# A change to a kernel

A Trainium2 kernel in raw Bass. Each change is traced through the code before it is run; then its result is given, and at the end why.

## The inputs

From the reference program:

~~~python
kernel_name = 'mk_dlrm_tower_d1_rec_r8_8ad175'
~~~

The reference program's inputs, by name, type and shape:

~~~text
dense_ctx: float32 [1024, 16]
ids: int32 [1024, 39]
tbl_0: float32 [12500, 16]
tbl_1: float32 [125000, 16]
tbl_2: float32 [125000, 16]
tbl_3: float32 [1250, 16]
tbl_4: float32 [1250, 16]
tbl_5: float32 [1250, 16]
tbl_6: float32 [1250, 16]
tbl_7: float32 [1250, 16]
tbl_8: float32 [12500, 16]
tbl_9: float32 [125000, 16]
tbl_10: float32 [12500, 16]
tbl_11: float32 [12500, 16]
tbl_12: float32 [1250, 16]
tbl_13: float32 [1000, 16]
tbl_14: float32 [1250, 16]
tbl_15: float32 [12500, 16]
tbl_16: float32 [12500, 16]
tbl_17: float32 [125000, 16]
tbl_18: float32 [125000, 16]
tbl_19: float32 [125000, 16]
tbl_20: float32 [1000, 16]
tbl_21: float32 [1000, 16]
tbl_22: float32 [125000, 16]
tbl_23: float32 [1250, 16]
tbl_24: float32 [125000, 16]
tbl_25: float32 [1000, 16]
tbl_26: float32 [12500, 16]
tbl_27: float32 [125000, 16]
tbl_28: float32 [125000, 16]
tbl_29: float32 [125000, 16]
tbl_30: float32 [125000, 16]
tbl_31: float32 [1250, 16]
tbl_32: float32 [1250, 16]
tbl_33: float32 [1250, 16]
tbl_34: float32 [1000, 16]
tbl_35: float32 [1250, 16]
tbl_36: float32 [1250, 16]
tbl_37: float32 [125000, 16]
tbl_38: float32 [125000, 16]
W_top1: float32 [400, 512]
b_top1: float32 [512]
W_top2: float32 [512, 256]
b_top2: float32 [256]
W_top3: float32 [256, 1]
L0_rec_f0: float32 [1521, 128]
L0_rec_f1: float32 [4992, 128]
L0_rec_f2: float32 [4992, 128]
~~~

## The kernel

This version passes the check below. Parts that the changes do not touch are left out, as marked.

~~~python
from contextlib import ExitStack
import concourse.bass as bass
from concourse import mybir
F32 = mybir.dt.float32
F32R = mybir.dt.float32r
I32 = mybir.dt.int32
ALU = mybir.AluOpType
ACT = mybir.ActivationFunctionType
AX = mybir.AxisListType
P = 128
B, NF, D = 1024, 39, 16
M = 128
BT = B // P
QG = 4
GB = P // QG
GN = GB * D
JT = GN // P
TB = P // D
TPB = QG * JT
NG = QG * BT
NT = TPB * BT
FC = NF + 1
SHIFTS = NF // 2 + 1
BLK = P // NF
KT = SHIFTS // BLK
FAR = BLK * KT
K0 = KT + 1
SEL = BLK * NF
ROW_PARTS = [(0, NF), (NF, NF), (2 * NF, NF), (SEL, P - SEL)]
EXTRA = P - SEL
FAR_TILES, FAR_FIELD = 4, NF - FAR
ROWS = [P - k if k < FAR_TILES else SEL for k in range(KT)]
FIRST_ROWS = [SEL] * KT + [2 * NF]
SPLIT = (1, 3)
COPIES = [2 if k in SPLIT else 1 for k in range(KT)]
LEFT_FIELD, LEFT_PARTNER, LEFT_RUNS = EXTRA, EXTRA + FAR, 4
LEFT_N = FAR_FIELD - LEFT_FIELD
LEFT_PAIRS = LEFT_RUNS * LEFT_N
# ... lines 39 to 46 stand in the diff
BANKS = 6
FUSED = (1, 3, 6, 9)
SCALED = tuple(c for c in range(CH) if c not in FUSED)
# ... lines 50 to 52 left out
PLACE = {c: 4 * i + (3 if i >= NSC // 2 else 0) for i, c in enumerate(SCALED)}
PLACES = 4 * NSC + 3
FUSE = {1: 1, 3: 5, 6: 9, 9: 14}
R0, R1 = 13, 17
NST = 17
# ... lines 58 to 90 stand in the diff
    return {u: n for n, u in enumerate(uses)}
def sum_bank_uses():
    uses = [("sum", 0)]
    for g in range(NG):
        bt, q = divmod(g, QG)
        if q and bt:
            uses.append(("l2", bt - 1, q - 1))
# ... lines 98 to 106 left out
def bank_uses():
    uses = []
# ... lines 109 to 117 left out
    bt, q = divmod(g, QG)
    return bt - 2 if q == 0 and bt >= 2 else None
RING_USE, READ_BY = ring_uses()
BANK_USES = bank_uses()
BANK = {u: n % BANKS for n, u in enumerate(BANK_USES)}
BANK_PREVIOUS = {u: BANK_USES[n - BANKS] for n, u in enumerate(BANK_USES) if n >= BANKS}
S_USE = small_bank_uses()
C_USE = sum_bank_uses()
# ... lines 126 to 139 stand in the diff
        def sb(name, shape, dt=F32):
            return ctx.enter_context(nc.sbuf_tensor(name, shape, dt))
        def ps(name, cols=512):
            return ctx.enter_context(nc.psum_tensor(name, [P, cols], F32))
        def sem(name):
            return ctx.enter_context(nc.semaphore(name))
        f1_high = sb("f1_high", [P, NF, M], F32R)
# ... lines 147 to 149 left out
        f0_left = sb("f0_left", [LEFT, M], F32R)
        w1_sb = sb("w1_sb", [P, 3, 512])
        w1_dense = sb("w1_dense", [P, 512])
        w2_sb = sb("w2_sb", [P, 4, 256])
        w3_sb = sb("w3_sb", [P, 2])
        b1_sb = sb("b1_sb", [P, 4])
        b2_sb = sb("b2_sb", [P, 2])
        ident = sb("ident", [P, P])
# ... lines 158 to 164 stand in the diff
        base = sb("base", [P, 2, GN])
        base_left, left_pairs = sb("base_left", [LEFT, GN]), sb("left_pairs", [LEFT, GN])
        left_x = sb("left_x", [LEFT, GN], F32R)
        shifted = sb("shifted", [P, KT - 1, GN])
        pairs = sb("pairs", [P, RING, GN])
        cur0_high = sb("cur0_high", [P, 2, GN], F32R)
# ... lines 171 to 176 left out
        G = sb("G", [P, 2 * FC * P])
# ... lines 178 to 180 left out
        left_f0 = G[0:LEFT, FC * P + (K0 + 1) * M:FC * P + (K0 + 3) * M].rearrange("p (i m) -> p i m", m=M)
        z0 = sb("z0", [P, 3 * P])
        z_dense = sb("z_dense", [P, B])
        h1 = sb("h1", [P, 4, P])
        h2 = sb("h2", [P, 2, P])
        y = h1[0:1, 0, :]
        z2 = h2[:, 0, :]
        y_col = block[:, 0:BT - 1]
# ... lines 189 to 196 stand in the diff
        f1_in, f1_high_ready, f1_ready = [sem(f"f1_in{i}") for i in range(3)], sem("f1_high_ready"), sem("f1_ready")
# ... lines 198 to 208 stand in the diff
        first_pairs, pairs_ready = sem("first_pairs"), sem("pairs_ready")
        cur0_summed, cur0_high_ready, cur0_ready = sem("cur0_summed"), sem("cur0_high_ready"), sem("cur0_ready")
        c_read = sem("c_read")
        y_filled, scaled, acc_steps = sem("y_filled"), sem("scaled"), sem("acc_steps")
        s_filled, s_read, block_made = sem("s_filled"), sem("s_read"), sem("block_made")
        g_read, half_ready = sem("g_read"), sem("half_ready")
        l2_filled = sem("l2_filled")
        last_read = sem("last_read")
        m1_filled, m2_filled, m3_filled, y_ready = sem("m1_filled"), sem("m2_filled"), sem("m3_filled"), sem("y_ready")
        t1_filled, t1_read, t2_filled, t2_read, t3_filled = (
            sem("t1_filled"), sem("t1_read"), sem("t2_filled"), sem("t2_read"), sem("t3_filled"))
# ... lines 220 to 223 left out
        FAR_RUNS = []
# ... lines 225 to 230 left out
        F0_EXT, F0_LOADS = 3, 2 * (2 * BLK - 1) + 2 + 2 * len(FAR_RUNS)
# ... lines 232 to 256 left out
        def load_left_f0(eng):
            for j in range(3):
                for r in range(LEFT_RUNS):
                    row = j * LEFT_PAIRS + r * LEFT_N
                    u, v = LEFT_FIELD, LEFT_PARTNER + r
                    eng.dma_start(left_f0[row:row + LEFT_N, 0, :], f0_rows(u, v, LEFT_N)).then_inc(left_f0_in, 16)
                    eng.dma_start(left_f0[row:row + LEFT_N, 1, :], f0_rows(v, u, LEFT_N)).then_inc(left_f0_in, 16)
        def y_bank(use):
            return Y[:, 512 * BANK[use]:512 * (BANK[use] + 1)]
        def bank(t, c):
            return y_bank(("chunk", t, c))
        def g_bank(n, r):
            if r < 2:
                return (S, C)[r][:]
# ... lines 271 to 340 stand in the diff
                    sp.dma_start(left_pairs[rows_j, :], left_pairs[0:LEFT_PAIRS, :]).then_inc(left_copied, 16)
                if g == 3:
                    sp.dma_start(f2_sb[:], f2.rearrange("(f g) m -> g f m", g=M)).then_inc(f2_in, 16)
                    sp.dma_start(w1_sb[:], w1[0:3 * P, :].rearrange("(k p) n -> p k n", p=P)).then_inc(mlp_in, 16)
                    sp.wait_ge(dense_zero, 2)
                    sp.dma_start(w1_dense[0:D, :], w1[3 * P:3 * P + D, :]).then_inc(mlp_in, 16)
                    sp.dma_start(w2_sb[:], w2.rearrange("(k p) n -> p k n", p=P)).then_inc(mlp_in, 16)
# ... lines 348 to 358 left out
            sp.wait_ge(y_out, 32)
        @blk.gpsimd
        def _(pool):
            pool.memset(ident[:], 0.0).then_inc(consts_made, 1)
            pool.memset(block[:], 1.0).then_inc(consts_made, 1)
            pool.wait_ge(consts_made, 2)
            pool.affine_select(out=ident[:], in_=ident[:], compare_op=ALU.not_equal, fill=1.0, base=0,
                               pattern=[[-1, P]], channel_multiplier=1).then_inc(consts_made, 1)
            pool.affine_select(out=block[:], in_=block[:], compare_op=ALU.is_ge, fill=0.0, base=0,
                               pattern=[[-D, TB]], channel_multiplier=1).then_inc(block_ready, 1)
# ... lines 369 to 389 stand in the diff
                if g >= 2:
                    pool.wait_ge(s_filled, S_USE["G", g - 2] + 1)
                for i in range(RB):
                    ins = pool.tensor_scalar(x_block[:, q % 2, :, i * FC:(i + 1) * FC], x_col[:, q, :, :],
                                             half_block[:, i:i + 1], None, ALU.mult)
                ins.then_inc(block_made, 1)
            def pair(g, k):
                z = RING_USE[g, k]
# ... lines 398 to 428 stand in the diff
            for g in range(NG):
                bt, q = divmod(g, QG)
                for j in range(JT):
                    t = JT * g + j
# ... lines 433 to 440 stand in the diff
                                left_products(g + 1)
                            elif ks[i] == "low":
                                left_low(g + 1)
# ... lines 444 to 451 stand in the diff
                        spread(g + 1)
        @blk.scalar
        def _(act):
            lo = 0
            for i, hi in enumerate(f1_cuts):
                act.dma_start(f1_raw[:, lo * M:hi * M].rearrange("p (f m) -> p f m", m=M),
                              f1.rearrange("(f g) m -> g f m", g=M)[:, lo:hi, :]).then_inc(f1_in[i], 16)
                lo = hi
            act.dma_start(dense_sb, dense.rearrange("(t p) c -> p t c", p=P)).then_inc(dense_in, 16)
            lo = 0
            for i, hi in enumerate(f1_cuts):
                act.wait_ge(f1_in[i], 16)
                act.activation(f1_high[:, lo:hi, :].rearrange("p f m -> p (f m)"), f1_raw[:, lo * M:hi * M],
                               ACT.Copy).then_inc(f1_high_ready, 1)
                lo = hi
            for h in range(2):
                act.wait_ge(dense_filled, h + 1)
                if h == 0:
# ... lines 470 to 499 stand in the diff
                               S[:, 0:JT * 2 * NF].rearrange("p (j f) -> p j f", j=JT)[:, :, 0:NF],
                               ACT.Copy).then_inc(s_read, 1)
            def split_cur0(g):
# ... lines 503 to 510 stand in the diff
                tiles = g_tiles(n)
                b0, nj = TB * (tiles[0] % TPB), len(tiles)
                to = g_half(tiles[0] // TPB)[:, :, b0:b0 + TB * nj].rearrange("p f (j r i) -> p r j i f", r=RT, i=RB)
                return act.activation(to[:, r, :, :, :],
                                      g_bank(n, r)[:, 0:nj * RB * FC].rearrange("p (j i f) -> p j i f", i=RB, f=FC),
                                      ACT.Copy)
            def read_g_banks(n):
                act.wait_ge(s_filled, S_USE["G", n] + 1)
# ... lines 519 to 522 left out
            def scale_chunk(t, c):
# ... lines 524 to 527 left out
                for i, f in enumerate(CH_F[c]):
                    ins = act.activation(scaled_x[:, :, PLACE[c] + i], where[:, i * M:(i + 1) * M], ACT.Copy,
                                         scale=x_col[:, t // JT % QG, t % JT, f:f + 1])
                ins.then_inc(scaled, 1)
            def relu1(bt, where, done):
                act.wait_ge(m1_filled, bt + 1)
                for m in range(4):
                    ins = act.activation(h1[:, m, :], where[:, m * P:(m + 1) * P], ACT.Relu, bias=b1_sb[:, m:m + 1])
                ins.then_inc(done, 1)
            def relu2(bt, where, done):
                act.wait_ge(m2_filled, bt + 1)
                for m in range(2):
                    ins = act.activation(h2[:, m, :], where[:, m * P:(m + 1) * P], ACT.Relu, bias=b2_sb[:, m:m + 1])
                ins.then_inc(done, 1)
            def read_y(bt, where, done):
# ... lines 543 to 553 stand in the diff
                    t = JT * g + j
                    with_mlp = mlp is not None and j == 0
                    for c in range(CH):
                        if c in SCALED:
                            scale_chunk(t, c)
# ... lines 559 to 571 stand in the diff
                        if g == NG - 1 and CH * j + c == AT_LAST_G - 2:
# ... lines 573 to 578 stand in the diff
            act.wait_ge(s_filled, S_USE["G", NG] + 1)
            read_g(NG, 0).then_inc(s_read, 1)
            read_g(NG, 2).then_inc(g_read, 1)
            relu2(BT - 2, late, last_read)
            read_y(BT - 2, late, last_read)
# ... lines 584 to 594 left out
        def _(dve):
# ... lines 596 to 604 left out
            for r, k, end in ((P, 0, FAR_TILES), (SEL, FAR_TILES, KT), (2 * NF, KT, K0)):
                dve.tensor_tensor(f0_sum[0:r, k:end, :], f0_sum[0:r, k:end, :], f0_mirror[0:r, k:end, :],
                                  ALU.add).then_inc(f0_ready, 1)
            lo = 0
            for i, hi in enumerate(f1_cuts):
                dve.wait_ge(f1_high_ready, i + 1)
                dve.tensor_tensor(f1_low[:, lo:hi, :].rearrange("p f m -> p (f m)"), f1_raw[:, lo * M:hi * M],
                                  f1_high[:, lo:hi, :].rearrange("p f m -> p (f m)").bitcast(F32),
# ... lines 613 to 644 stand in the diff
                                  ALU.subtract).then_inc(cur0_ready, 1)
                dve.tensor_reduce(z0[:, GB * g % (3 * P):GB * g % (3 * P) + GB],
                                  C[:].rearrange("p (b d) -> p b d", d=D), AX.X, ALU.add).then_inc(c_read, 1)
            def layer2_read(bt, part):
                z = z2
                dve.wait_ge(l2_filled, L2_PARTS * bt + part + 1)
                if part == 0:
                    dve.tensor_copy(z, C[:, 0:P]).then_inc(c_read, 1)
                else:
                    dve.wait_ge(c_read, C_USE["l2", bt, part])
                    dve.tensor_tensor(z, C[:, 0:P], z, ALU.add).then_inc(c_read, 1)
            def fuse(t, c):
                q, j = t // JT % QG, t % JT
                dve.wait_ge(y_filled, CH * t + c + 1)
                for i, f in enumerate(CH_F[c]):
# ... lines 660 to 666 left out
                    else:
# ... lines 668 to 672 left out
                        dve.scalar_tensor_tensor(to, src, x, acc, ALU.mult, ALU.add).then_inc(acc_steps, 1)
            def tile(t, g, q, j):
                n0 = NST * t
                fuse(t, FUSED[0])
# ... lines 677 to 683 stand in the diff
                dve.tensor_reduce(scaled_x[:, :, FIRST_SUM], scaled_x[:, :, 0:HALF],
                                  AX.X, ALU.add).then_inc(acc_steps, 1)
                fuse(t, FUSED[3])
                dve.wait_ge(scaled, NSC * t + NSC)
                dve.wait_ge(acc_steps, n0 + R1 - 1)
                if t >= CUR1_RING:
# ... lines 690 to 708 stand in the diff
            for r in (1, 3):
                dve.tensor_copy(last_b[:, r, :, :], g_bank(NG, r)[:, 0:RB * FC].rearrange("p (i f) -> p i f", f=FC))\
                   .then_inc(c_read if r == 1 else g_read, 1)
            dve.wait_ge(l2_filled, L2_PARTS * (BT - 1) + 1)
            dve.tensor_copy(z2, C[:, 0:P]).then_inc(c_read, 1)
        @blk.tensor
        def _(pe):
            pe.wait_ge(consts_made, 3)
            pe.wait_ge(dense_in, 16)
            for t in range(BT):
                ins = pe.matmul(Y[0:D, (4 + t // 4) * 512 + (t % 4) * P:(4 + t // 4) * 512 + (t % 4 + 1) * P],
                                dense_sb[:, t, :], ident[:], start=True, stop=True)
                if t % 4 == 3:
                    ins.then_inc(dense_filled, 1)
            def s_free(use):
                if S_BEFORE[use]:
                    pe.wait_ge(s_read, S_BEFORE[use])
                if X_BEFORE[use]:
# ... lines 727 to 745 stand in the diff
                ins.then_inc(s_filled, 1)
# ... lines 747 to 763 stand in the diff
            def bank_free(use):
                previous = BANK_PREVIOUS.get(use)
                if previous and previous[0] == "G":
                    _, n, r = previous
                    pe.wait_ge(g_read, 2 * n + r - 1)
                elif previous:
                    _, t, c = previous
# ... lines 771 to 774 left out
            def g_products(n):
# ... lines 776 to 780 left out
                tiles = g_tiles(n)
                pe.wait_ge(acc_steps, NST * (tiles[-1] + 1))
                pe.wait_ge(block_made, tiles[0] // JT + 1)
                for i, t in enumerate(tiles):
                    for r in (1, 2, 3, 0):
                        b = slice(r * RB * D, (r + 1) * RB * D)
                        ins = pe.matmul(g_bank(n, r)[:, i * RB * FC:(i + 1) * RB * FC], cur1[b, t % CUR1_RING, :],
                                        x_block[b, t // JT % 2, t % JT, :], start=True, stop=True)
                ins.then_inc(s_filled, 1)
            def layer2(bt, fs, first, end):
                half = g_half(bt)
                for f in fs:
                    ins = pe.matmul(C[:, 0:P], f2_sb[:, f, :], half[:, f, :], start=f == first, stop=f == end - 1)
                if fs[-1] == end - 1:
                    ins.then_inc(l2_filled, 1)
            def mlp1(bt, ms, where):
                cols = slice(P * bt, P * (bt + 1))
                for m in ms:
# ... lines 799 to 802 left out
                    ins = pe.matmul(where[:, w], w1_sb[:, 2, w], z2, start=False, stop=True)
                if ms[-1] == 3:
                    ins.then_inc(m1_filled, 1)
            def mlp2(where):
                for m in range(2):
                    for k in range(4):
                        ins = pe.matmul(where[:, m * P:(m + 1) * P], w2_sb[:, k, m * P:(m + 1) * P], h1[:, k, :],
                                        start=k == 0, stop=k == 3)
                ins.then_inc(m2_filled, 1)
            def mlp3(where):
                for k in range(2):
                    ins = pe.matmul(where[:, 0:1], h2[:, k, :], w3_sb[:, k:k + 1], start=k == 0, stop=k == 1)
                ins.then_inc(m3_filled, 1)
            def chunk(t, c):
                bank_free(("chunk", t, c))
                g, j = divmod(t, JT)
                lo, hi = CH_F[c][0], CH_F[c][-1] + 1
# ... lines 820 to 827 left out
            pe.wait_ge(dense_read, 2)
            pe.wait_ge(warm, 1)
# ... lines 830 to 849 stand in the diff
                    t = JT * g + j
                    if s == 0:
                        pe.wait_ge(cur0_ready, g + 1)
                        if g == QG + 1:
# ... lines 854 to 856 left out
                    if q and bt and s < len(L2_SLICES):
                        if s == 0:
                            pe.wait_ge(s_read, S_BEFORE["G", QG * bt - 1] + 1)
# ... lines 860 to 862 left out
                    if mlp is not None and j == 0:
# ... lines 864 to 868 left out
                            pe.wait_ge(c_read, C_USE["mlp", mlp, 1])
                            mlp2(C[:])
# ... lines 871 to 887 stand in the diff
                return pe.matmul(tail_bank(m), w[:, m * P:(m + 1) * P], z, start=start, stop=stop)
            def tail_first(m):
                tail1(m, w1_dense, z_dense[:, cols], True, False)
                tail1(m, w1_sb[:, 0, :], z0[:, P * (bt % 3):P * (bt % 3 + 1)], False, False)
            pe.wait_ge(g_read, 2 * NG)
            pe.wait_ge(c_read, C_USE["l2", BT - 2, L2_PARTS - 1] + 1)
# ... lines 894 to 946 left out
~~~

## The check

Each version is built for the chip and then run in the instruction-level simulator with its race detector on. The run must end, and the outputs must be finite and agree with the reference within bounds. A version can fail by a data race, a semaphore race, a deadlock, NaN or inf, wrong values, a read of memory that it has not written, or a refusal by the build. The simulator fills memory that was never written with NaN and refuses most reads of bytes that still belong to an earlier tile.

## Change 1, to the kernel above

~~~diff
--- before.py
+++ after.py
@@ -39,8 +39,9 @@
 LEFT = 3 * LEFT_PAIRS
 LEFT_COPIES = 2 * LEFT_RUNS + 4
 RING = 3
+FIRST = 2
 def ring_uses():
-    uses = [(0, k) for k in range(K0)] + [(g, k) for g in range(1, NG) for k in range(KT)]
+    uses = [(g, k) for g in range(NG) for k in range(K0 if g < FIRST else KT)]
     return {u: n for n, u in enumerate(uses)}, [K0 * g + k for g, k in uses]
 CH = 10
 CH_F = [range(4 * c, min(4 * c + 4, NF)) for c in range(CH)]
@@ -58,33 +59,40 @@
 SLOTS = JT * CH
 AT_SUM = [13 + 3 * k for k in range(K0)]
 AT_MLP2 = 5
-AT_X = (5, 15, 19, 23)
 AT_LEFT_HIGH = 24
 RT = 4
 RB = TB // RT
 AT_G, AT_LAST_G = CH + 2, SLOTS - 2
-CUR1_RING = JT + 2
+CUR1_RING = JT + 1
 AT_SCALARS = SLOTS - 1
 L2_PARTS = 3
 L2_F = NF // L2_PARTS
 L2_SLICES = [range(0, 4), range(4, 7), range(7, 10), range(10, 13)]
-EARLY = 16
-FIRST_EARLY = 4
-AHEAD = 10
+EARLY = 10
 LAST_FIELDS, WARM_PRODUCTS = 5, 22
 def g_tiles(n):
     if n < NG - 1:
         return range(JT * n, JT * (n + 1))
     return range(NT - JT, NT - 1) if n == NG - 1 else range(NT - 1, NT)
+def rows_in(bt):
+    return P - GB if bt == 0 else P
+def at_x(g):
+    bt, q = divmod(g, QG)
+    if g == 0:
+        return 0, (28, 30, 32, 34)
+    if q != 2 or bt + 1 == BT:
+        return None, ()
+    return bt + 1, (30, 32, 34, 36) if bt == 0 else (5, 15, 19, 23)
 def small_bank_uses():
-    uses = [("scalars", 0), ("scalars", 1)]
+    uses = [("scalars", 0)]
     for g in range(NG):
-        bt, q = divmod(g, QG)
-        for j in range(JT):
-            if g and j == AT_G // CH:
-                uses.append(("G", g - 1))
-            if q == 2 and bt + 1 < BT:
-                uses.append(("x", bt + 1, j))
+        bt, places = at_x(g)
+        events = [(s, ("x", bt, i)) for i, s in enumerate(places)]
+        if g:
+            events.append((AT_G, ("G", g - 1)))
+        uses += [u for _, u in sorted(events)]
+        if g == 0:
+            uses.append(("scalars", 1))
         if g + 2 < NG:
             uses.append(("scalars", g + 2))
     uses += [("G", NG - 1), ("G", NG)]
@@ -126,14 +134,14 @@
 X_BEFORE = {u: sum(v[0] == "x" and S_USE[v] < n for v in S_USE) for u, n in S_USE.items()}
 S_BEFORE = {u: n - X_BEFORE[u] for u, n in S_USE.items()}
 def gathers_in_tile(t):
-    if t < TPB - AHEAD:
-        n, tiles = NF - EARLY, TPB - AHEAD
-        return 1, range(EARLY + n * t // tiles, EARLY + n * (t + 1) // tiles)
-    step, u = divmod(t + AHEAD, TPB)
-    u, tiles = u - 2, TPB - 2
-    if step + 1 >= BT or u < 0:
-        return None
-    return step + 1, range(NF * u // tiles, NF * (u + 1) // tiles)
+    for bt in range(1, BT):
+        at = TPB * (bt - 1)
+        lo, hi = {1: (4, 10), 2: (11, at + 6)}.get(bt, (at - 8, at + 6))
+        if lo <= t < hi:
+            first = EARLY if bt == 1 else 0
+            n, u = NF - first, t - lo
+            return bt, range(first + n * u // (hi - lo), first + n * (u + 1) // (hi - lo))
+    return None
 def build(nc, dense, ids, tables, w1, b1, w2, b2, w3, f0, f1, f2, out):
     ctx = ExitStack()
     with ctx:
@@ -158,7 +166,8 @@
         block = sb("block", [P, TB])
         half_block = sb("half_block", [P, RB])
         warm_mark = sb("warm_mark", [1, 2])
-        ids_sb = sb("ids_sb", [P, BT, NF], I32)
+        ids_first, ids_rest = sb("ids_first", [GB, NF], I32), sb("ids_rest", [P - GB, NF], I32)
+        ids_sb = sb("ids_sb", [P, BT - 1, NF], I32)
         rows = sb("rows", [P, NF * D])
         rows_seq = sb("rows_seq", [P, D, P])
         x_seq = sb("x_seq", [P, 2, P, D])
@@ -189,8 +198,9 @@
         Y = ps("Y", BANKS * 512)
         S = ps("S")
         C = ps("C")
-        ids_in = sem("ids_in")
-        gathered, last_gathered = sem("gathered"), sem("last_gathered")
+        ids_first_in, ids_rest_in, ids_in = sem("ids_first_in"), sem("ids_rest_in"), sem("ids_in")
+        gathered, first_gathered, last_gathered = sem("gathered"), sem("first_gathered"), sem("last_gathered")
+        rest_gathered = sem("rest_gathered")
         consts_made, block_ready, ones_set = sem("consts_made"), sem("block_ready"), sem("ones_set")
         mirror_zero, f0_in, f0_ready = sem("mirror_zero"), sem("f0_in"), sem("f0_ready")
         f0_extended, warm = sem("f0_extended"), sem("warm")
@@ -198,11 +208,11 @@
         f2_in, dense_in, mlp_in = sem("f2_in"), sem("dense_in"), sem("mlp_in")
         dense_zero = sem("dense_zero")
         dense_filled, dense_read = sem("dense_filled"), sem("dense_read")
-        first_filled, first_read, rest_read = sem("first_filled"), sem("first_read"), sem("rest_read")
+        first_filled, first_read = sem("first_filled"), sem("first_read")
         first_rows, rows_taken, x_read = sem("first_rows"), sem("rows_taken"), sem("x_read")
         based = [sem("based_even"), sem("based_odd")]
         copied = [sem(f"copied{k}") for k in range(1, KT)]
-        pool_copied = sem("pool_copied")
+        far_copied = sem("far_copied")
         left_f0_in, left_f0_ready = sem("left_f0_in"), sem("left_f0_ready")
         left_copied, left_made, left_high_ready = sem("left_copied"), sem("left_made"), sem("left_high_ready")
         left_low_ready = sem("left_low_ready")
@@ -271,70 +281,88 @@
             return y_bank(("G", n, r)) if n < NG else bank(NT - 1, CH - 4 + r)
         def x_cols(bt, q):
             return x_seq[:, bt % 2, :, :].rearrange("p b d -> p (b d)")[:, GN * q:GN * (q + 1)]
+        def first_x(h):
+            n = D // 2
+            return (x_seq[:, 0, 0:GB, n * h:n * (h + 1)],
+                    Y[:, 512 * h:512 * h + n * GB].rearrange("p (d b) -> p b d", d=n))
         def g_half(bt):
             return G[:, (bt % 2) * (FC * P):(bt % 2 + 1) * (FC * P)].rearrange("p (f b) -> p f b", b=P)
         late = y_bank(("G", NG - 1, 3))
         def tail_bank(m):
             return (y_bank(("G", NG - 1, 2)), bank(NT - 1, 6), bank(NT - 1, 7), late)[m][:, 0:P]
         by_dim = rows[:].rearrange("p (f d) -> p d f", d=D)
-        def row_part(lo, n, f=0):
-            return rows_seq[:, :, lo + f:lo + n], by_dim[:, :, f:n]
+        def row_part(lo, n, f=0, rows_n=P):
+            return rows_seq[0:rows_n, :, lo + f:lo + n], by_dim[0:rows_n, :, f:n]
         FIRST_STEPS = len(ROW_PARTS) + 3
         def base_copy(eng, g, j):
             off = -KT * j % NF
             eng.dma_start(base[j * NF:(j + 1) * NF, g % 2, :], x_cols(*divmod(g, QG))[off:off + NF, :])\
                .then_inc(based[g % 2], 16)
-        POOL_COPY, POOL_COPIES = KT - 1, 3
         def shift_copy(eng, g, k):
-            done = pool_copied if g == 0 and k == POOL_COPY else copied[k - 1]
             cols = x_cols(*divmod(g, QG))
-            r = FIRST_ROWS[k] if g == 0 or k in SPLIT else ROWS[k]
-            eng.dma_start(shifted[0:r, k - 1, :], cols[k:k + r, :]).then_inc(done, 16)
-            if g and k in SPLIT:
-                eng.dma_start(shifted[r:ROWS[k], k - 1, :], cols[k + r:k + ROWS[k], :]).then_inc(done, 16)
-        def far_copies(eng):
-            cols = x_cols(0, 0)
+            r = FIRST_ROWS[k] if g < FIRST or k in SPLIT else ROWS[k]
+            eng.dma_start(shifted[0:r, k - 1, :], cols[k:k + r, :]).then_inc(copied[k - 1], 16)
+            if g >= FIRST and k in SPLIT:
+                eng.dma_start(shifted[r:ROWS[k], k - 1, :], cols[k + r:k + ROWS[k], :]).then_inc(copied[k - 1], 16)
+        def far_copies(eng, g):
+            cols = x_cols(*divmod(g, QG))
             for j, v in enumerate((FAR, FAR + 1 - KT)):
-                eng.dma_start(left_pairs[NF * j:NF * (j + 1), :], cols[v:v + NF, :]).then_inc(pool_copied, 16)
+                eng.dma_start(left_pairs[NF * j:NF * (j + 1), :], cols[v:v + NF, :]).then_inc(far_copied, 16)
+        def copied_by(g, k):
+            return 16 * (g + 1 if g < FIRST else FIRST + COPIES[k] * (g - FIRST + 1))
+        def based_by(g):
+            return 16 * (BLK + (BLK + 1) * (g // FIRST))
         blk = ctx.enter_context(nc.Block())
         @blk.sync
         def _(sp):
-            sp.dma_start(ids_sb[:], ids.rearrange("(t p) f -> p t f", p=P)).then_inc(ids_in, 16)
+            sp.dma_start(ids_first[:], ids[0:GB, :]).then_inc(ids_first_in, 16)
+            sp.dma_start(ids_rest[:], ids[GB:P, :]).then_inc(ids_rest_in, 16)
+            sp.dma_start(ids_sb[:], ids[P:B, :].rearrange("(t p) f -> p t f", p=P)).then_inc(ids_in, 16)
             sp.wait_ge(ids_in, 16)
             extend_f0(sp)
             sp.wait_ge(f0_extended, 16 * F0_EXT)
             load_f0(sp)
-            sp.wait_ge(first_read, 4)
-            for j in (0, 1):
-                base_copy(sp, 0, j)
+            sp.wait_ge(first_read, 2)
+            base_copy(sp, 0, 0)
             for k in (2, 4):
                 shift_copy(sp, 0, k)
-            for g in range(1, NG):
+            far_copies(sp, 0)
+            load_left_f0(sp)
+            sp.wait_ge(x_read, JT)
+            sp.wait_ge(first_pairs, K0)
+            for j in range(BLK):
+                base_copy(sp, 1, j)
+            for k in range(1, KT):
+                shift_copy(sp, 1, k)
+            far_copies(sp, 1)
+            for g in range(FIRST, NG):
                 bt, q = divmod(g, QG)
-                if bt == 0:
-                    sp.wait_ge(rest_read, 4)
-                elif q == 0:
-                    sp.wait_ge(x_read, JT * bt)
+                if q == 0:
+                    sp.wait_ge(x_read, JT * (bt + 1))
                 cols = x_cols(bt, q)
-                if g >= 3:
-                    sp.wait_ge(pairs_ready, KT * (g - 2))
+                if g >= 2 * FIRST:
+                    sp.wait_ge(pairs_ready, KT * (g - 2 * FIRST + 1))
                 else:
-                    sp.wait_ge(first_pairs, K0)
+                    sp.wait_ge(first_pairs, K0 * (g - FIRST + 1))
                 for j in range(BLK):
                     base_copy(sp, g, j)
                 sp.dma_start(base[SEL:P, g % 2, :], cols[FAR_FIELD:FAR_FIELD + EXTRA, :]).then_inc(based[g % 2], 16)
                 for k in range(1, KT):
-                    if g >= 2:
-                        sp.wait_ge(pairs_ready, KT * (g - 2) + k + 1)
+                    if g > FIRST:
+                        sp.wait_ge(pairs_ready, KT * (g - FIRST - 1) + k + 1)
+                    else:
+                        sp.wait_ge(first_pairs, K0 * (g - 1) + k + 1)
                     shift_copy(sp, g, k)
-                if g >= 2:
-                    sp.wait_ge(left_low_ready, g - 1)
+                if g > FIRST:
+                    sp.wait_ge(left_low_ready, g - FIRST)
+                else:
+                    sp.wait_ge(first_pairs, K0 * FIRST)
                 for r in range(LEFT_RUNS):
                     rows_r = slice(LEFT_N * r, LEFT_N * (r + 1))
                     f, v = LEFT_FIELD, LEFT_PARTNER + r
                     sp.dma_start(base_left[rows_r, :], cols[f:f + LEFT_N, :]).then_inc(left_copied, 16)
                     sp.dma_start(left_pairs[rows_r, :], cols[v:v + LEFT_N, :]).then_inc(left_copied, 16)
-                sp.wait_ge(left_copied, 16 * (LEFT_COPIES * (g - 1) + 2 * LEFT_RUNS))
+                sp.wait_ge(left_copied, 16 * (LEFT_COPIES * (g - FIRST) + 2 * LEFT_RUNS))
                 for j in (1, 2):
                     rows_j = slice(j * LEFT_PAIRS, (j + 1) * LEFT_PAIRS)
                     sp.dma_start(base_left[rows_j, :], base_left[0:LEFT_PAIRS, :]).then_inc(left_copied, 16)
@@ -369,21 +397,24 @@
             pool.wait_ge(block_ready, 1)
             pool.affine_select(out=block[:], in_=block[:], compare_op=ALU.is_ge, fill=0.0, base=D - 1,
                                pattern=[[D, TB]], channel_multiplier=-1).then_inc(block_ready, 1)
-            def gather(bt, fs):
+            def gather(out, index, bt, f, done):
+                pool.indirect_dma_start(
+                    out=out[:, f * D:(f + 1) * D], out_offset=None, in_=tables[f],
+                    in_offset=bass.IndirectOffsetOnAxis(ap=index[:, f:f + 1], axis=0),
+                ).then_inc(done, 16)
+            def gather_rows(bt, fs):
                 for f in fs:
-                    pool.indirect_dma_start(
-                        out=rows[:, f * D:(f + 1) * D], out_offset=None, in_=tables[f],
-                        in_offset=bass.IndirectOffsetOnAxis(ap=ids_sb[:, bt, f:f + 1], axis=0),
-                    ).then_inc(last_gathered if bt == 0 and f >= NF - LAST_FIELDS else gathered, 16)
+                    gather(rows[:], ids_sb[:, bt - 1, :], bt, f, gathered)
             def take_rows(bt, j):
                 if j == 0:
-                    pool.wait_ge(gathered, 16 * (NF * (bt + 1) - LAST_FIELDS))
-                    if bt > 1:
+                    if bt:
+                        pool.wait_ge(gathered, 16 * NF * bt)
                         pool.wait_ge(s_filled, S_USE["x", bt - 1, JT - 1] + 1)
                     else:
-                        pool.wait_ge(first_filled, 4)
+                        pool.wait_ge(rest_gathered, 16 * NF)
+                        pool.wait_ge(first_filled, 2)
                 lo, n = ROW_PARTS[j]
-                pool.tensor_copy(*row_part(lo, n)).then_inc(rows_taken, 1)
+                pool.tensor_copy(*row_part(lo, n, 0, rows_in(bt))).then_inc(rows_taken, 1)
             def spread(g):
                 bt, q = divmod(g, QG)
                 pool.wait_ge(s_read, S_BEFORE["scalars", g] + 1)
@@ -398,31 +429,37 @@
                 r = ROWS[k]
                 pool.wait_ge(cur0_summed, READ_BY[z - RING] + 1)
                 if k == 0:
-                    pool.wait_ge(based[g % 2], 16 * (BLK + 1) * (g // 2 + 1) - (0 if g % 2 else 16))
+                    pool.wait_ge(based[g % 2], based_by(g))
                     shift = x_cols(*divmod(g, QG))[0:r, :]
                 else:
-                    pool.wait_ge(copied[k - 1], 16 * (COPIES[k] * g + (0 if k == POOL_COPY else 1)))
+                    pool.wait_ge(copied[k - 1], copied_by(g, k))
                     shift = shifted[0:r, k - 1, :]
                 pool.tensor_tensor(pairs[0:r, z % RING, :], shift, base[0:r, g % 2, :], ALU.mult)\
                     .then_inc(pairs_ready, 1)
             def left_products(g):
-                pool.wait_ge(left_copied, 16 * LEFT_COPIES * g)
+                pool.wait_ge(left_copied, 16 * LEFT_COPIES * (g - FIRST + 1))
                 pool.tensor_tensor(left_pairs[:], left_pairs[:], base_left[:], ALU.mult).then_inc(left_made, 1)
             def left_low(g):
                 n = LEFT_PAIRS
-                pool.wait_ge(left_high_ready, g)
+                pool.wait_ge(left_high_ready, g - FIRST + 1)
                 pool.tensor_tensor(left_x[0:n, :], left_pairs[0:n, :], left_x[0:n, :].bitcast(F32), ALU.subtract)\
                     .then_inc(left_low_ready, 1)
+            pool.wait_ge(ids_first_in, 16)
+            early = NF - LAST_FIELDS
+            for f in range(early):
+                gather(rows[0:GB, :], ids_first[:], 0, f, first_gathered)
+            pool.memset(warm_mark[:], 0.0).then_inc(warm, 1)
+            for f in range(early, NF):
+                gather(rows[0:GB, :], ids_first[:], 0, f, last_gathered)
+            pool.wait_ge(first_rows, FIRST_STEPS)
+            pool.wait_ge(ids_rest_in, 16)
+            for f in range(NF):
+                gather(rows[0:P - GB, :], ids_rest[:], 0, f, rest_gathered)
+            for j in range(len(ROW_PARTS)):
+                take_rows(0, j)
+            pool.wait_ge(rows_taken, len(ROW_PARTS))
             pool.wait_ge(ids_in, 16)
-            gather(0, range(NF - LAST_FIELDS))
-            pool.memset(warm_mark[:], 0.0).then_inc(warm, 1)
-            gather(0, range(NF - LAST_FIELDS, NF))
-            pool.wait_ge(first_rows, FIRST_STEPS)
-            gather(1, range(FIRST_EARLY))
-            pool.wait_ge(first_read, 4)
-            shift_copy(pool, 0, POOL_COPY)
-            far_copies(pool)
-            gather(1, range(FIRST_EARLY, EARLY))
+            gather_rows(1, range(EARLY))
             pool.wait_ge(ones_set, 1)
             pool.wait_ge(half_ready, 1)
             spread(0)
@@ -433,8 +470,8 @@
                     now = gathers_in_tile(t)
                     fs = list(now[1]) if now else []
                     if now and now[0] > 1 and now[1][0] == 0:
-                        pool.wait_ge(rows_taken, len(ROW_PARTS) * (now[0] - 1))
-                    ks = ((0, 1, 2), (3, 4, 5), ("left", "low"), ())[j] if g + 1 < NG else ()
+                        pool.wait_ge(rows_taken, len(ROW_PARTS) * now[0])
+                    ks = ((0, 1, 2), (3, 4, 5), ("left", "low"), ())[j] if FIRST <= g + 1 < NG else ()
                     for i in range(max(len(ks), len(fs))):
                         if i < len(ks):
                             if ks[i] == "left":
@@ -444,8 +481,11 @@
                             else:
                                 pair(g + 1, ks[i])
                         if i < len(fs):
-                            gather(now[0], fs[i:i + 1])
-                    if q == 1 and j >= 2 and bt + 1 < BT:
+                            gather_rows(now[0], fs[i:i + 1])
+                    if bt == 0 and q == 2 and j == 2:
+                        for part in range(len(ROW_PARTS)):
+                            take_rows(1, part)
+                    if bt and q == 1 and j >= 2 and bt + 1 < BT:
                         for part in ((0, 1), (2, 3))[j - 2]:
                             take_rows(bt + 1, part)
                     if j == JT - 1 and g + 1 < NG:
@@ -470,30 +510,23 @@
                     act.wait_ge(dense_zero, 1)
                 act.activation(z_dense[0:D, h * 512:(h + 1) * 512], Y[0:D, (4 + h) * 512:(5 + h) * 512],
                                ACT.Copy).then_inc(dense_read, 1)
-            act.wait_ge(f0_extended, 16 * F0_EXT)
-            load_left_f0(act)
             early = NF - LAST_FIELDS
-            act.wait_ge(gathered, 16 * early)
-            act.activation(*row_part(0, early), ACT.Copy).then_inc(first_rows, 1)
+            act.wait_ge(first_gathered, 16 * early)
+            act.activation(*row_part(0, early, 0, GB), ACT.Copy).then_inc(first_rows, 1)
             act.wait_ge(last_gathered, 16 * LAST_FIELDS)
-            act.activation(*row_part(0, NF, early), ACT.Copy).then_inc(first_rows, 1)
-            for i in (0, 2):
-                act.wait_ge(first_filled, i + 1)
-                act.activation(x_seq[:, 0, 0:GB, 4 * i:4 * i + 4],
-                               Y[:, 512 * i:512 * (i + 1)].rearrange("p (d b) -> p b d", d=4)[:, 0:GB, :],
-                               ACT.Copy).then_inc(first_read, 1)
-            act.wait_ge(first_read, 4)
-            base_copy(act, 0, 2)
-            for k in (1, 3):
+            act.activation(*row_part(0, NF, early, GB), ACT.Copy).then_inc(first_rows, 1)
+            act.wait_ge(first_filled, 1)
+            act.activation(*first_x(0), ACT.Copy).then_inc(first_read, 1)
+            act.wait_ge(first_read, 2)
+            for j in (1, 2):
+                base_copy(act, 0, j)
+            for k in (1, 3, 5):
                 shift_copy(act, 0, k)
-            for i in range(4):
-                act.activation(x_seq[:, 0, GB:P, 4 * i:4 * i + 4],
-                               Y[:, 512 * i:512 * (i + 1)].rearrange("p (d b) -> p b d", d=4)[:, GB:P, :],
-                               ACT.Copy).then_inc(rest_read, 1)
             def read_transposes(bt, i):
+                n = rows_in(bt)
                 act.wait_ge(s_filled, S_USE["x", bt, i] + 1)
-                act.activation(x_seq[:, bt % 2, :, 4 * i:4 * i + 4],
-                               S[:].rearrange("p (d b) -> p b d", d=4), ACT.Copy).then_inc(x_read, 1)
+                act.activation(x_seq[:, bt % 2, P - n:P, 4 * i:4 * i + 4],
+                               S[:, 0:4 * n].rearrange("p (d b) -> p b d", d=4), ACT.Copy).then_inc(x_read, 1)
             def read_scalars(g):
                 act.wait_ge(s_filled, S_USE["scalars", g] + 1)
                 act.activation(x_col[:, g % QG, :, 0:NF],
@@ -503,8 +536,8 @@
                 act.wait_ge(cur0_summed, K0 * (g + 1))
                 act.activation(cur0_high[:, g % 2, :], C[:], ACT.Copy).then_inc(cur0_high_ready, 1)
             def left_high(g):
-                act.wait_ge(left_made, g)
-                if g >= 2:
+                act.wait_ge(left_made, g - FIRST + 1)
+                if g > FIRST:
                     act.wait_ge(cur0_summed, K0 * g)
                 act.activation(left_x[:], left_pairs[:], ACT.Copy).then_inc(left_high_ready, 1)
             def read_g(n, r):
@@ -543,11 +576,11 @@
                 act.wait_ge(m3_filled, bt + 1)
                 act.activation(y_col[:, bt:bt + 1], where[:, 0:1], ACT.Copy).then_inc(done, 1)
             read_scalars(0)
-            read_scalars(1)
             split_cur0(0)
             for g in range(NG):
                 bt, q = divmod(g, QG)
                 mlp = mlp_in_group(g)
+                x_bt, x_places = at_x(g)
                 if mlp == 0:
                     act.wait_ge(mlp_in, 96)
                 for j in range(JT):
@@ -559,13 +592,13 @@
                         if c == 1:
                             if g and j == AT_G // CH:
                                 read_g_banks(g - 1)
-                            if j == JT - 1 and g + 1 < NG:
+                            if j == JT - 1 and FIRST <= g + 1 < NG:
                                 split_cur0(g + 1)
                             if with_mlp:
                                 relu1(mlp, C[:], c_read)
-                        if CH * j + c in AT_X and q == 2 and bt + 1 < BT:
-                            read_transposes(bt + 1, AT_X.index(CH * j + c))
-                        if CH * j + c == AT_LEFT_HIGH and g + 1 < NG:
+                        if CH * j + c in x_places:
+                            read_transposes(x_bt, x_places.index(CH * j + c))
+                        if CH * j + c == AT_LEFT_HIGH and FIRST <= g + 1 < NG:
                             left_high(g + 1)
                         if c == AT_MLP2 and with_mlp:
                             relu2(mlp, C[:], c_read)
@@ -573,6 +606,9 @@
                             read_g_banks(NG - 1)
                     if with_mlp:
                         read_y(mlp, C[:], c_read)
+                    if j == JT - 1 and g == 0:
+                        read_scalars(1)
+                        split_cur0(1)
                     if j == JT - 1 and g + 2 < NG:
                         read_scalars(g + 2)
             relu1(BT - 2, late, last_read)
@@ -613,32 +649,35 @@
                                   ALU.subtract).then_inc(f1_ready, 1)
                 lo = hi
             early = NF - LAST_FIELDS
-            dve.wait_ge(gathered, 16 * early)
+            dve.wait_ge(first_gathered, 16 * early)
             for lo, n in ((NF, early), (2 * NF, early), (SEL, P - SEL)):
-                dve.tensor_copy(*row_part(lo, n)).then_inc(first_rows, 1)
+                dve.tensor_copy(*row_part(lo, n, 0, GB)).then_inc(first_rows, 1)
             dve.wait_ge(last_gathered, 16 * LAST_FIELDS)
             for lo in (NF, 2 * NF):
-                dve.tensor_copy(*row_part(lo, NF, early)).then_inc(first_rows, 1)
-            for i in (1, 3):
-                dve.wait_ge(first_filled, i + 1)
-                dve.tensor_copy(x_seq[:, 0, 0:GB, 4 * i:4 * i + 4],
-                                Y[:, 512 * i:512 * (i + 1)].rearrange("p (d b) -> p b d", d=4)[:, 0:GB, :])\
-                   .then_inc(first_read, 1)
-            for k in range(K0):
-                r = FIRST_ROWS[k]
-                if k >= RING:
-                    dve.wait_ge(cur0_summed, k - RING + 1)
-                if k == 0:
-                    dve.wait_ge(first_read, 4)
-                    dve.wait_ge(based[0], 16 * BLK)
-                    shift = x_cols(0, 0)[0:r, :]
-                else:
-                    if k >= POOL_COPY:
-                        dve.wait_ge(pool_copied, 16 * POOL_COPIES)
+                dve.tensor_copy(*row_part(lo, NF, early, GB)).then_inc(first_rows, 1)
+            dve.wait_ge(first_filled, 2)
+            dve.tensor_copy(*first_x(1)).then_inc(first_read, 1)
+            def make_pairs(g):
+                for k in range(K0):
+                    r, z = FIRST_ROWS[k], RING_USE[g, k]
+                    if z >= RING:
+                        dve.wait_ge(cur0_summed, READ_BY[z - RING] + 1)
+                    if k == 0:
+                        if g:
+                            dve.wait_ge(x_read, JT)
+                        else:
+                            dve.wait_ge(first_read, 2)
+                        dve.wait_ge(based[g], based_by(g))
+                        shift = x_cols(0, g)[0:r, :]
+                    elif k < KT:
+                        dve.wait_ge(copied[k - 1], copied_by(g, k))
+                        shift = shifted[0:r, k - 1, :]
                     else:
-                        dve.wait_ge(copied[k - 1], 16)
-                    shift = shifted[0:r, k - 1, :] if k < KT else left_pairs[0:r, :]
-                dve.tensor_tensor(pairs[0:r, k % RING, :], shift, base[0:r, 0, :], ALU.mult).then_inc(first_pairs, 1)
+                        dve.wait_ge(far_copied, 32 * (g + 1))
+                        shift = left_pairs[0:r, :]
+                    dve.tensor_tensor(pairs[0:r, z % RING, :], shift, base[0:r, g, :], ALU.mult)\
+                       .then_inc(first_pairs, 1)
+            make_pairs(0)
             def split_cur0(g):
                 dve.wait_ge(cur0_high_ready, g + 1)
                 dve.tensor_tensor(cur0_low[:, g % 2, :], C[:], cur0_high[:, g % 2, :].bitcast(F32),
@@ -677,7 +716,7 @@
                 fuse(t, FUSED[1])
                 if j == 0 and q and g >= QG:
                     layer2_read(g // QG - 1, q - 1)
-                if j == JT - 1 and g + 1 < NG:
+                if j == JT - 1 and FIRST <= g + 1 < NG:
                     split_cur0(g + 1)
                 fuse(t, FUSED[2])
                 dve.wait_ge(scaled, NSC * t + NSC // 2)
@@ -690,19 +729,22 @@
                     dve.wait_ge(s_filled, S_USE["G", (t - CUR1_RING) // JT] + 1)
                 dve.tensor_reduce(cur1[:, t % CUR1_RING, :], scaled_x[:, :, FIRST_SUM:PLACES],
                                   AX.X, ALU.add).then_inc(acc_steps, 1)
-            dve.wait_ge(left_f0_in, 16 * 6 * LEFT_RUNS)
-            dve.tensor_tensor(left_f0[:, 0, :], left_f0[:, 0, :], left_f0[:, 1, :], ALU.add).then_inc(left_f0_ready, 1)
-            dve.wait_ge(left_f0_ready, 1)
-            dve.tensor_copy(f0_left[:], left_f0[:, 0, :]).then_inc(left_f0_ready, 1)
-            dve.wait_ge(left_f0_ready, 2)
-            dve.tensor_tensor(f0_left[64:LEFT, :], left_f0[64:LEFT, 0, :], f0_left[64:LEFT, :].bitcast(F32),
-                              ALU.subtract).then_inc(left_f0_ready, 1)
-            dve.wait_ge(left_f0_ready, 3)
-            dve.tensor_copy(f0_left[64:2 * LEFT_PAIRS, :], left_f0[64:2 * LEFT_PAIRS, 0, :]).then_inc(left_f0_ready, 1)
             split_cur0(0)
             for g in range(NG):
                 for j in range(JT):
                     tile(JT * g + j, g, g % QG, j)
+                if g == 0:
+                    make_pairs(1)
+                    dve.wait_ge(left_f0_in, 16 * 6 * LEFT_RUNS)
+                    dve.tensor_tensor(left_f0[:, 0, :], left_f0[:, 0, :], left_f0[:, 1, :], ALU.add).then_inc(left_f0_ready, 1)
+                    dve.wait_ge(left_f0_ready, 1)
+                    dve.tensor_copy(f0_left[:], left_f0[:, 0, :]).then_inc(left_f0_ready, 1)
+                    dve.wait_ge(left_f0_ready, 2)
+                    dve.tensor_tensor(f0_left[64:LEFT, :], left_f0[64:LEFT, 0, :], f0_left[64:LEFT, :].bitcast(F32),
+                                      ALU.subtract).then_inc(left_f0_ready, 1)
+                    dve.wait_ge(left_f0_ready, 3)
+                    dve.tensor_copy(f0_left[64:2 * LEFT_PAIRS, :], left_f0[64:2 * LEFT_PAIRS, 0, :]).then_inc(left_f0_ready, 1)
+                    split_cur0(1)
             dve.wait_ge(s_filled, S_USE["G", NG] + 1)
             b0 = TB * (TPB - 1)
             last_b = g_half(BT - 1)[:, :, b0:b0 + TB].rearrange("p f (r i) -> p r i f", i=RB)
@@ -727,19 +769,18 @@
                     pe.wait_ge(x_read, X_BEFORE[use])
             def transposes(bt, i):
                 s_free(("x", bt, i))
-                pe.wait_ge(rows_taken, len(ROW_PARTS) * bt)
+                pe.wait_ge(rows_taken, len(ROW_PARTS) * (bt + 1))
+                b = rows_in(bt)
                 for n in range(4):
-                    ins = pe.transpose(S[:, n * P:(n + 1) * P], rows_seq[:, 4 * i + n, :], ident[:])
+                    ins = pe.transpose(S[:, n * b:(n + 1) * b], rows_seq[0:b, 4 * i + n, :], ident[0:b, 0:b])
                 ins.then_inc(s_filled, 1)
             def scalars(g):
                 bt, q = divmod(g, QG)
                 s_free(("scalars", g))
                 if g == 0:
-                    pe.wait_ge(first_read, 4)
-                elif g < QG:
-                    pe.wait_ge(rest_read, 4)
+                    pe.wait_ge(first_read, 2)
                 else:
-                    pe.wait_ge(x_read, JT * bt)
+                    pe.wait_ge(x_read, JT * (bt + 1))
                 for j in range(JT):
                     ins = pe.transpose(S[:, j * 2 * NF:(j + 1) * 2 * NF],
                                        x_cols(bt, q)[0:2 * NF, j * P:(j + 1) * P], ident[0:2 * NF, 0:2 * NF])
@@ -747,17 +788,17 @@
             def cur0_sum(g, k):
                 if k == 0 and g:
                     pe.wait_ge(c_read, C_USE["sum", g])
-                if g and k == KT:
-                    pe.wait_ge(left_low_ready, g)
-                    if g == 1:
+                if g >= FIRST and k == KT:
+                    pe.wait_ge(left_low_ready, g - FIRST + 1)
+                    if g == FIRST:
                         pe.wait_ge(left_f0_ready, 4)
                     w, x = f0_left[:], left_x[:]
                 else:
-                    if g:
-                        pe.wait_ge(pairs_ready, KT * (g - 1) + k + 1)
+                    if g >= FIRST:
+                        pe.wait_ge(pairs_ready, KT * (g - FIRST) + k + 1)
                         r = ROWS[k]
                     else:
-                        pe.wait_ge(first_pairs, k + 1)
+                        pe.wait_ge(first_pairs, K0 * g + k + 1)
                         r = FIRST_ROWS[k]
                     w, x = f0_sum[0:r, k, :], pairs[0:r, RING_USE[g, k] % RING, :]
                 pe.matmul(C[:], w, x, start=k == 0, stop=k == K0 - 1).then_inc(cur0_summed, 1)
@@ -830,20 +871,21 @@
             for _ in range(WARM_PRODUCTS):
                 pe.matmul(Y[:, 4 * 512:4 * 512 + P], ident[:], ident[:], start=True, stop=True)
             pe.wait_ge(first_rows, FIRST_STEPS)
-            for i in range(4):
-                for n in range(4):
-                    ins = pe.transpose(Y[:, 512 * i + n * P:512 * i + (n + 1) * P], rows_seq[:, 4 * i + n, :], ident[:])
-                ins.then_inc(first_filled, 1)
+            for d in range(D):
+                h, n = divmod(d, D // 2)
+                ins = pe.transpose(Y[:, 512 * h + n * GB:512 * h + (n + 1) * GB], rows_seq[0:GB, d, :],
+                                   ident[0:GB, 0:GB])
+                if n == D // 2 - 1:
+                    ins.then_inc(first_filled, 1)
             scalars(0)
             pe.wait_ge(f0_ready, 3)
             for k in range(K0):
                 cur0_sum(0, k)
-            scalars(1)
             pe.wait_ge(f1_ready, len(f1_cuts))
             pe.wait_ge(dense_read, 2)
-            pe.wait_ge(rest_read, 4)
             for g in range(NG):
                 bt, q = divmod(g, QG)
+                x_bt, x_places = at_x(g)
                 mlp = mlp_in_group(g)
                 for s in range(SLOTS):
                     j, c = divmod(s, CH)
@@ -871,17 +913,22 @@
                         if c == 9:
                             pe.wait_ge(c_read, C_USE["mlp", mlp, 2])
                             mlp3(C[:])
-                    if s in AT_X and q == 2 and bt + 1 < BT:
-                        transposes(bt + 1, AT_X.index(s))
+                    if s in x_places:
+                        transposes(x_bt, x_places.index(s))
                     if s == AT_G and g:
                         g_products(g - 1)
                     if s == AT_LAST_G and g == NG - 1:
                         g_products(g)
-                    if s in AT_SUM and g + 1 < NG:
+                    if s in AT_SUM and FIRST <= g + 1 < NG:
                         cur0_sum(g + 1, AT_SUM.index(s))
-                    if s == AT_SCALARS and g + 2 < NG:
+                    if s == AT_SCALARS and 0 < g and g + 2 < NG:
                         scalars(g + 2)
                     chunk(t, c)
+                if g == 0:
+                    scalars(1)
+                    for k in range(K0):
+                        cur0_sum(1, k)
+                    scalars(2)
             bt, t = BT - 1, NT - 1
             cols = slice(P * bt, P * (bt + 1))
             def tail1(m, w, z, start, stop):
~~~

### Trace

1. Hunks in order.
   - Constants: `FIRST = 2`, ring uses, `at_x`, `rows_in`, `CUR1_RING` 6 to 5, `EARLY` 10, S-bank use order.
   - `gathers_in_tile` is rewritten.
   - Buffers `ids_first`, `ids_rest` and `ids_sb` with 7 steps; semaphores `first_gathered`, `rest_gathered`, `far_copied`, `ids_first_in`, `ids_rest_in`.
   - Helpers: `first_x`, `shift_copy`, `far_copies`, `copied_by`, `based_by`.
   - SP, Pool, ACT, DVE and PE streams: batch tile 0 is split into 32 first rows and 96 rest rows; group 1 goes through `make_pairs(1)`.

2. Constants. B=1024, BT=8, GB=32, GN=512, JT=4, TB=8, TPB=16, NG=32, NT=128, BLK=3, SHIFTS=20, KT=6, FAR=18, K0=7, SEL=117, EXTRA=11. FAR_FIELD=21, LEFT_N=10, LEFT_PAIRS=40, LEFT=120. SLOTS=40, CH=10. AT_SUM = 13,16,...,31.

3. Ring uses: g=0 and g=1 take 7 each, then 6. RING_USE[g,k] for g=2 starts at 14. READ_BY is K0*g+k. `pair(2,0)`: z=14, READ_BY[11] = (1,4) = 11, so the wait is `cur0_summed` ≥ 12, the sum that read slot 2. `pairs_ready` for g≥2 is 6(g-2)+k+1, matching `cur0_sum`. Slots agree.

4. S bank order. g=0: scalars0, x(0,0..3), scalars1, scalars2. PE order: `scalars(0)`, transposes at slots 28, 30, 32, 34, then `scalars(1)`, `scalars(2)` after group 0. AT_SCALARS is skipped for g=0. g=1: G0 at 12, scalars3 at 39. g=2: places 30–36 for x(1,·), G1 at 12 first, then scalars4. For g=6 the places are 5, G at 12, 15, 19, 23, which sorting reproduces. ACT reads G at slot 11 (j=1, c=1) and x at its place, so x5, G11, x15: the same order. `S_BEFORE` therefore counts correctly, with x reads on `x_read`. At the end of g=0, ACT does `read_scalars(1)`, `split_cur0(1)`, `read_scalars(2)`. PE issues scalars1, sums, scalars2. `scalars(2)` waits for s_read 2, supplied by `read_scalars(1)`. This order closes.

5. Can the g=0 transposes deadlock? `transposes(0,0)` at slot 28 waits `rows_taken` ≥ 4. Pool does rest gathers after `first_rows` 7, then `take_rows(0,0)` waits `rest_gathered` 624 and `first_filled` 2. PE supplies `first_filled` before the groups. Pool then waits `rows_taken` 4, gathers 10, `spread(0)` and so on. PE chunks for tile 0 need ACT and DVE only; the `block_made` wait belongs to G products at g=1. No cycle appears.

6. Are rest rows aligned in x_seq? `rows_seq[0:96, d, :]` is transposed to S[:, n*96:(n+1)*96] with identity 96×96; 4*96=384 ≤ 512. ACT writes x_seq[:, 0, 32:128, 4i:4i+4] from `(d b) -> b d`. The destination starts at P-n=32, correct for bt=0. For bt>0, n=128 and the slice is 0:128. `first_x`: n=8, 8*32=256 columns in banks 0 and 1. DVE reads bank 1 after `first_filled` 2. ACT reads bank 0 after 1 while PE writes bank 1: different banks.

7. Is overwriting of `rows` by rest gathers safe? Pool waits `first_rows` 7: ACT 2, DVE 3+2 = 7 = len(ROW_PARTS)+3. Good. Is the overwriting of rows_seq by `take_rows(0)` safe? `first_filled` 2 is attached to the last transpose of each half, and matmuls complete in order. Then `gather_rows(1, range(10))` overwrites rows after `rows_taken` 4 and on all cores. It also waits `ids_in`.

8. Gather counts. bt=1: early 10, then tiles 4..9 cover 10..38. Group 2 j=2 is tile 10: `take_rows(1,·)` waits `gathered` 16*39, issued by tile 9. Good. bt=2: lo=11, hi=22; at=16. t=11, first range starts at 0: range(0,3), so the wait `rows_taken` ≥ 4*2=8 runs, matching the copies at tile 10. bt=2 take at g=5, j=2: t=22, `gathered` 16*78; done by t=21. bt=3: at=32, 24..37; take at g=9 j=2 = 38. `rows_taken` ≥ 12 at t=24: takes at 22, 23 finished. Start u=0: range(0,3), first element 0. bt=7: at=96, 88..101, take at 102. Good. Tile 10 for bt=1: loop excludes it and bt=2 begins at 11.

9. Take for bt=1 waits `s_filled` of x(0,3): slot 34 of g=0, earlier. Take bt=2 waits x(1,3), g=2 slot 36. Fine. Does Pool at tile 10 hold something PE needs before gathering? Tile 8, 9 do pairs of g=3. `transposes(1,0)` at slot 30 in g=2 waits `rows_taken` 8: Pool tile 10 includes left(3), low(3) first, then takes. `left_low(3)` waits `left_high_ready` 2; ACT gives that at slot 24 of g=2, before slot 30, after `left_made` 2 and `cur0_summed` ≥ 21. Sums of g=2 end at slot 31 of g=1. Closed. PE `cur0_sum(3,0..5)` at slots 13..28 need pairs from Pool tiles 8, 9; the wait for slots 13+ is fine.

10. x_seq parity overwrite. x(2,·) writes buffer 0 in g=6. Readers of batch tile 0 are base, shift, far and left copies, scalars and `k=0` shifts of g≤3. Pair(3,0) precedes `pairs_ready` for sums of g=3, which precede g=6. x(1,·) writes buffer 1, first use. Scalars for g≥1: `x_read` ≥ 4(bt+1). Group 4's copies on SP wait `x_read` 8.

11. SP order: `far_copies(sp,0)`, `load_left_f0`, then `x_read` 4 and `first_pairs` 7, so base, shifted and left_pairs are free. Base for g=1 goes to base[:,1]; `based[1]` reaches 48, and `based_by(1)` = 16*3 = 48. Base g=2: `based_by(2)` = 16*(3+4)=112: 48+64 = 112. g=3 the same on odd. `based_by(4)` = 16*(3+8)=176: correct. `copied_by(1,k)` 32. g=2: 16*(2+COPIES). Correct. SP g=2 base waits `first_pairs` 7 for base[:,0]; shifted waits 7+k+1 (shift k of group 1). left_pairs wait 14. g=3: base[:,1] waits `first_pairs` 14; shift waits 6*0+k+1; left waits `left_low_ready` 1, which follows `left_products(2)`. g=4 base waits `pairs_ready` 6. Does base_left get protected? left_low follows left_products. Correct; `left_copied` intermediate wait at g=2: 16*(0+8)=128, total LEFT_COPIES 12.

12. Does `load_left_f0` before G use clash? left_f0 lives in G second half, columns FC*P + 8*M to +10*M: fields 8..9 of `g_half(1)`. `g_half(1)` is written for batch tile 1 from G products of g=4, well after g=0. Deadlock test: DVE `left_f0_in` wait is after `make_pairs(1)`. SP issues it earlier. The load waits for f0_extended; SP waited already. But f0_left is read at `cur0_sum(2,6)`, guarded by `left_f0_ready` 4. `f0_left`'s former source position was also G. Is G at those columns also aliased by f1_raw or f0_mirror? `K0 + 1` in the slice suggests f0_mirror in the first K0 slots, and f1_raw's placement is in a left-out line; ACT issued this load in the old order after f0_extended too. The address is unchanged; SP issues it after `first_read` 2, later than before relative to other work.

13. Does x_seq for group 1 arrive before `make_pairs(1)`? DVE waits `x_read` 4, `based[1]` 48. SP needs `first_pairs` 7 for group 1 copies, satisfied. Pair slots: z=7, wait READ_BY[4]+1 = 5. z=10 is (1,3): READ_BY[7]+1 = 8, PE's `cur0_sum(1,0)`, which waits `c_read` C_USE["sum",1]: split_cur0(0)'s reduce, one. PE issues `scalars(1)` first, whose `s_free` waits `x_read` 4 and s_read 1. DVE tiles 0–3 must finish: PE chunks of g=0 are all issued before. No cycle. `split_cur0(1)` on DVE waits ACT high after `cur0_summed` 14. Good.

14. C between sum1 and sum2: `cur0_sum(2,0)` at slot 13 of g=1 waits `c_read` 3. Z0 written then. DVE's `split_cur0(2)` occurs in g=1 j=3, since FIRST <= 2. Good; and C uses for l2 are unchanged as bt ≥ 1. x_col for g=1 is written by ACT `read_scalars(1)` before tile 4; DVE `fuse` reads x_col after `y_filled` only in the printed lines, with parts left out. PE at g=1 s=0 waits `cur0_ready` 2, whose increment follows ACT `split_cur0(1)`, which follows `read_scalars(1)` on ACT in order; ACT's own scale reads of x_col come after completion-dependent events too (`cur0_ready` by way of `y_filled`). `spread(1)` waits `s_read`. In program order `spread(1)` is at Pool tile 3: `S_BEFORE["scalars",1]+1` = 2, ACT's `read_scalars(1)`.

15. `spread(g+1)` at Pool tile 3 for g=0 now waits for late `read_scalars(1)`; Pool then does pair(2,·) in tiles 4 and 5. Sum 2 at slot 13 of g=1. SP copies for g=2 are independent of Pool's `spread(1)`. No cycle. `spread(2)` at tile 7 waits block of G0: `s_filled` for G0 at slot 12 of g=1, with `block_made` 1. Good.

16. CUR1_RING 5: tile t writes slot t%5 with a wait on G[(t-5)//4]. t=5: G0, issued by PE at slot 12 of g=1, which is tile 5 c=2, needing `acc_steps` of tile 3. DVE tile 5 final reduce waits G0, PE reaches slot 12 after chunks through (5,1). `bank_free` for chunk (5,1) reuses a bank up to 6 uses back, with G uses interleaved: it needs tile 4 reads. No dependence on tile 5's end. t=8: (3)//4=0, fine; slot 3 held tile 3. t=9: tile 4, G1 at slot 12 of g=2 = tile 10 at... slot 12 is j=1, tile 9. Fine. Last G products: G31 covers tiles 124–126 at slot 38 of g=31 and needs `acc_steps` of tile 126. t=125 waits G30, t=127 waits (122)//4=30, issued at slot 12. Then G32 reads tile 127, slot 2; 126 slot 1. Good.

17. Bank bases: group 0 transposes used Y banks 0 and 1; chunk(0,·) starts overwriting them. PE formerly waited `rest_read`; now `scalars(0)` waits `first_read` 2. Covered. Warm products write Y bank 4 after `dense_read` 2.

18. Space: ids_first and ids_rest add 312 bytes per partition, ids_sb drops 156, cur1 drops one ring entry of 128×4 = 512 bytes. Net less. Start partitions: ids_rest is read at 0:96 and DVE/ACT output at 0:32. Base rows at 39 are DMA only. `left_pairs` rows 0:78 for far.

19. Semaphore race question: `copied[k-1]` for g=0 comes from SP for 2, 4 and from ACT for 1, 3, 5, and g=1 from SP. SP's g=1 copies follow `first_pairs` 7, after all g=0 waits. `based[0]` receives 16 from SP and 32 from ACT; the full 48 is awaited. For g=2, k copies add after `first_pairs` 7+k+1, so each earlier wait has passed. `based[0]` at g=2 follows `first_pairs` 7. `left_copied` g=3 increments follow `left_low_ready` 1. `far_copied` g=1 increments follow `first_pairs` 7. `gathered` increments for bt=2 start after `rows_taken` 8, behind the 624 wait. All closed.

20. Forecast: the riskiest new access is the write of base, shifted and left_pairs for group 1, closed by `sp.wait_ge(first_pairs, K0)` and `sp.wait_ge(x_read, JT)`. Next is the shorter cur1 ring, closed by its G wait. The printed lines show no fault; left-out aliases in G remain a small risk. A pass is expected.

Verdict before the run: it passes the check (chance of passing: 84 in 100).

### Result

The version passed the check. It also gave the right result on a Trainium2 chip.

## Why change 1 passed

A near version failed with a data race:

~~~text
PsumBankConflict: PSUM bank conflict (core 0): Activation READ(Y) and the earlier PE WRITE(Y) both use PSUM bank 0, partitions 0-31, and nothing orders them: the earlier instruction is PE instruction #46 and engine Activation is only synchronized with PE instructions through #38.
Prior Instruction I-13037 :  PE Matmult out=[dt.float32@Y_set+480:[[3072, 128], [1, 32]]] in=[dt.float32@ident_set:[[128, 32], [1, 32]], dt.float32@rows_seq_set+1920:[[2048, 32], [1, 128]]] start_tensor_calc=True stop_tensor_calc=True is_transpose=True tile_size=(32, 128) tile_position=(0, 0)  update:S[first_filled]++1
[cut]
~~~

From that version to this one:

~~~diff
--- before.py
+++ after.py
@@ -285,5 +285,5 @@
             n = D // 2
             return (x_seq[:, 0, 0:GB, n * h:n * (h + 1)],
-                    Y[:, n * h * GB:n * (h + 1) * GB].rearrange("p (d b) -> p b d", d=n))
+                    Y[:, 512 * h:512 * h + n * GB].rearrange("p (d b) -> p b d", d=n))
         def g_half(bt):
             return G[:, (bt % 2) * (FC * P):(bt % 2 + 1) * (FC * P)].rearrange("p (f b) -> p f b", b=P)
@@ -873,6 +873,8 @@
             pe.wait_ge(first_rows, FIRST_STEPS)
             for d in range(D):
-                ins = pe.transpose(Y[:, d * GB:(d + 1) * GB], rows_seq[0:GB, d, :], ident[0:GB, 0:GB])
-                if d % (D // 2) == D // 2 - 1:
+                h, n = divmod(d, D // 2)
+                ins = pe.transpose(Y[:, 512 * h + n * GB:512 * h + (n + 1) * GB], rows_seq[0:GB, d, :],
+                                   ident[0:GB, 0:GB])
+                if n == D // 2 - 1:
                     ins.then_inc(first_filled, 1)
             scalars(0)
~~~

The weakest place is the new first transposition, where ScalarE starts reading half 0 while TensorE is still writing half 1. ACT waits only `act.wait_ge(first_filled, 1)`, which covers d = 0 to 7.

This version keeps the halves apart with `Y[:, 512 * h:512 * h + n * GB]` in `first_x` and the matching PE output. Half 0 fills columns 0 to 255 of bank 0, and half 1 fills columns 512 to 767, which is bank 1. DVE reads bank 1 after `first_filled` 2. The later reuse of both banks waits for `first_read` 2 inside `scalars(0)`.

The near version wrote `Y[:, d * GB:(d + 1) * GB]`, so all 16 × 32 = 512 columns lay in bank 0. Its message names the write at `Y_set+480`, which is d = 15. That is PE instruction #46, while ACT is synchronized only through #38, eight transposes earlier at d = 7. The columns were disjoint, but the bank was shared.

The PSUM page of the Trainium skill states the rule: two engines must be kept apart per bank and 32-partition quadrant, not per address. By that page, such overlapping accesses raise a collision error and can return wrong data on the chip. The near version on a chip is not run. In it the ACT and DVE reads also shared bank 0 with nothing printed ordering them, so that pair was likely a second conflict (not run).

The trace in hindsight. The forecast was right. Step 6 decided it, with 8 × 32 = 256 columns per half, and "ACT reads bank 0 after 1 while PE writes bank 1: different banks". Step 17 closed the reuse of those banks. Step 20 ranked the group 1 copies as riskiest, though the near version broke at the place of step 6.

Step 8 is false for bt = 3: "Start u=0: range(0,3)". The span is tiles 24 to 37, so 39 // 14 = 2 and the range is range(0, 2). Its first element is still 0, so the `rows_taken` wait stands.

Step 12 rested on left-out lines for what else lives in `G`. Step 18 took the size of `cur1` from a left-out declaration. The pass shows that neither caused a failure in this run.

To carry over. When a change packs a PSUM transfer so that one engine reads the first part while TensorE writes the next, check that the parts lie in different banks or 32-partition quadrants, or that the read and the writes into its bank and quadrant are kept apart, for example by a reader that waits for the last write. Disjoint columns are not enough.
